# A change to a kernel

A Trainium2 kernel in raw Bass for eight cores. Each change is traced through the code before it is run; then its result is given, and at the end why.

## The inputs

From the reference program:

~~~python
kernel_name = 'mk_xattn_ffn_d1_seqx_r2_7c7620'
~~~

The reference program's inputs, by name, type and shape, before any split over the cores:

~~~text
x: float32 [4, 2048, 512]
ctx_1024: float32 [4, 77, 512]
fside_Bx16xSxS2_0: float32 [4, 16, 2048, 77]
L0_xattn_wq_w: float32 [512, 512]
L0_xattn_wk_w: float32 [512, 512]
L0_xattn_wv_w: float32 [512, 512]
L0_xattn_proj_w: float32 [512, 512]
L0_xattn_proj_b: float32 [512]
L0_ffn_w_fc: float32 [2048, 512]
L0_ffn_b_fc: float32 [2048]
L0_ffn_w_proj: float32 [512, 2048]
L0_ffn_b_proj: float32 [512]
~~~

## The kernel

This version passes the check below. Parts that the changes do not touch are left out, as marked.

~~~python
from contextlib import ExitStack
import numpy as np
import concourse.bass as bass
from concourse import mybir
ALU = mybir.AluOpType
ACT = mybir.ActivationFunctionType
AX_X = mybir.AxisListType.X
F32 = mybir.dt.float32
F32R = mybir.dt.float32r
BF16 = mybir.dt.bfloat16
I32 = mybir.dt.int32
CORES = 8
P = 128
# ... lines 14 to 20 left out
def at_least(eng, sem, value):
    if value > 0:
        eng.wait_ge(sem, value)
def xattn_ffn(nc, x, ctx_t, bias, wq, wk, wv, wp, proj_b, w_fc, b_fc, w_proj, b_proj, out, b_scratch):
    S, D = x.shape
    KEYS = ctx_t.shape[1]
    F = w_fc.shape[0]
    DC, FC = D // P, F // P
    HD = D // HEADS
    HG = P // HD
    G = HEADS // HG
    GK = HG * KEYS
# ... lines 33 to 36 left out
    PR = -(-HK // NPT)
# ... lines 38 to 44 left out
    TILES = S // P
    QT = 4
    NB, XB = F // BLOCK, D // BLOCK
    B_FC, B_PROJ, B_OUT, BS = 0, F // D, F // D + 1, F // D + 2
    BR = BS * D // P
    WCH = F // D
    WCHUNKS = 2 * (F // (WCH * P))
    assert TILES == 2 * QT and G == 4 and WCH == 4 and HG * HD == P and WCHUNKS == 8
    stack = ExitStack()
    with stack:
# ... lines 55 to 63 left out
        ident_bf = sb("ident_bf", [P, P], BF16)
        wq_hi = sb("wq_hi", [P, DC, D], F32R)
        wq_lo = sb("wq_lo", [P, DC, D], F32R)
        wp_hi = sb("wp_hi", [P, DC, D], F32R)
        wp_lo = sb("wp_lo", [P, DC, D], F32R)
        wfc_t = sb("wfc_t", [P, F // P, DC, P], BF16)
        wpj_t = sb("wpj_t", [P, FC, D], BF16)
# ... lines 71 to 75 left out
        x_all = sb("x_all", [P, TILES, D], F32)
        ones = sb("ones", [P, P], BF16)
        pick = sb("pick", [P, 2, P], BF16)
        b_rows = sb("b_rows", [P, 2, D], BF16)
        ctx_sb = sb("ctx_sb", [P, DC, KEYS], F32)
        v_rows = sb("v_rows", [P, HH, 2, VD], F32)
        bias_in = sb("bias_in", [P, 2, SC], F32)
        xn = sb("xn", [P, QT, D], F32)
        xn_hi = sb("xn_hi", [P, DC, QT * P], F32R)
        xn_lo = sb("xn_lo", [P, DC, QT * P], F32R)
        q_hi = sb("q_hi", [P, 2, G, QT * P], F32R)
        q_lo_first = sb("q_lo_first", [P, G, QT, P], F32R)
        prob = sb("prob", [P, 2, SC], F32)
        o_rows = sb("o_rows", [P, D], F32)
# ... lines 90 to 100 left out
        hid = sb("hid", [P, 2, F], F32)
        hq = sb("hq", [P, 2, F], BF16)
# ... lines 103 to 116 left out
        wk_raw, wv_raw = raw_fc[:, 0:DC, :], raw_fc[:, DC:, :]
# ... lines 118 to 122 left out
        hq_t = prob[:].rearrange("p a b -> p (a b)")[:, 0:F].bitcast(BF16).rearrange("p (s c n) -> p s c n", s=2, c=FC)
        xn2 = xn[:, 0:2, :]
        hid_slot = [hid[:, 0, :], hid[:, 1, :], pairs[:, 0:F]]
        xq = xn[:, 2, :].bitcast(BF16).rearrange("p (s d) -> p s d", s=2)
        xq_t = xn[:, 3, :].bitcast(BF16).rearrange("p (s c n) -> p s c n", s=2, c=DC)
        psum = stack.enter_context(nc.psum_tensor("psum", [P, 8 * 512], F32))
        banks = psum[:].rearrange("p (b n) -> p b n", b=8)
        bank = [banks[:, b, :] for b in range(8)]
        TP_BANKS, AV_BANK, TO_BANK, PJ_BANK = (5, 4), 6, 4, 5
# ... lines 132 to 138 stand in the diff
        ident_zero, ident_ready, zeroed = sem("ident_zero"), sem("ident_ready"), sem("zeroed")
        x_loaded = [sem(f"x_loaded{t}") for t in range(TILES)]
        wq_loaded = [sem(f"wq_loaded{i}") for i in range(2)]
        wk_loaded, wv_loaded, wp_loaded = sem("wk_loaded"), sem("wv_loaded"), sem("wp_loaded")
        ctx_loaded, b_loaded = sem("ctx_loaded"), sem("b_loaded")
        b_hi_ready, b_rest_ready, b_mid_ready = sem("b_hi_ready"), sem("b_rest_ready"), sem("b_mid_ready")
        ones_ready, pick_zeroed = sem("ones_ready"), sem("pick_zeroed")
        b_lo_ready, b_stored, b_rows_ready = sem("b_lo_ready"), sem("b_stored"), sem("b_rows_ready")
# ... lines 147 to 159 left out
        x2_ready = sem("x2_ready")
# ... lines 161 to 164 left out
        ln2_stats, ln2_moments, ln2_ve, ln2_rstd = sem("ln2_stats"), sem("ln2_moments"), sem("ln2_ve"), sem("ln2_rstd")
        ln2_scales = sem("ln2_scales")
        xn2_ready, x_amax, x_exp, x_mag = sem("xn2_ready"), sem("x_amax"), sem("x_exp"), sem("x_mag")
        x_sum_pool = sem("x_sum_pool")
        x_sum, xq_ready, t3_done, xq_t_ready = sem("x_sum"), sem("xq_ready"), sem("t3_done"), sem("xq_t_ready")
        u_done, gelu_ready = sem("u_done"), sem("gelu_ready")
        h_amax, h_exp, h_mag, h_sum = sem("h_amax"), sem("h_exp"), sem("h_mag"), sem("h_sum")
        hq_ready, t4_done, hq_t_ready = sem("hq_ready"), sem("t4_done"), sem("hq_t_ready")
# ... lines 173 to 181 stand in the diff
            first = U_PAIRS[(2 * t + hf) % 3][0]
            return banks[:, first:first + 2, :].rearrange("p b n -> p (b n)")
        def u_bank(t, k):
            return bank[U_PAIRS[(2 * t + k // 2) % 3][k % 2]]
        runs = []
        for c in range(NPT):
            i = STARTS[c] if c == 0 else STARTS[c - 1] + PR
            while i < STARTS[c] + PR:
# ... lines 190 to 195 left out
        def _(sp):
            def load_x(t):
                sp.dma_start(x_all[:, t, :], x[t * P:(t + 1) * P, :]).then_inc(x_loaded[t], 16)
            def load_weight(dst, src, loaded):
                sp.dma_start(dst, src.rearrange("(r p) d -> p r d", p=P)).then_inc(loaded, 16)
            def load_b(src, first, n):
                rows = slice(first * (D // P), (first + n) * (D // P))
                sp.dma_start(b_raw[rows], src.rearrange("(r n) -> r n", n=P)).then_inc(b_loaded, 16)
            def place_b():
# ... lines 205 to 208 left out
                slots = [(k, 0, B_FC + k) for k in range(F // D)] + [(0, 1, B_PROJ), (1, 1, B_OUT)]
                for i, side, k in slots:
                    sp.dma_start(b_rows[i * HD:i * HD + 3, side, :], b_scratch[:, k * D:(k + 1) * D]).then_inc(b_rows_ready, 16)
            def load_bias(t):
                at_least(sp, biased, 2 * (t - 1))
                sp.dma_start(bias_in[:, t % 2, :], bias[t * P:(t + 1) * P, :]).then_inc(bias_loaded[t % 2], 16)
            def load_chunk(c, hf):
                at_least(sp, wchunk_q, 2 * (c - 2) + hf + 1)
                half = slice(hf * (F // 2), (hf + 1) * (F // 2))
                if c < WCHUNKS // 2:
                    first = (c * WCH + hf * (WCH // 2)) * P
                    src = w_fc[first:first + F // D // 2 * P, :].rearrange("(r p) d -> p r d", p=P)
                    dst = hid[:, c % 2, half].rearrange("p (r d) -> p r d", r=WCH // 2)
                else:
                    r = c - WCHUNKS // 2
                    src, dst = w_proj[r * P:(r + 1) * P, half], hid[:, c % 2, half]
                sp.dma_start(dst, src).then_inc(wchunk_loaded[c % 2][hf], 16)
            def transpose_chunk(c, hf):
                sp.wait_ge(wchunk_q, 2 * c + hf + 1)
                if c < WCHUNKS // 2:
                    sp.wait_ge(v_done, 1)
                    first = c * WCH + hf * (WCH // 2)
                    dst = wfc_t[:, first:first + WCH // 2].rearrange("p r k m -> p (r k) m")
                else:
                    sp.wait_ge(wp_lo_ready, 1)
                    r = c - WCHUNKS // 2
                    dst = wpj_t[:, hf * (FC // 2):(hf + 1) * (FC // 2), r * P:(r + 1) * P]
                sp.dma_start_transpose(dst, hq[:, c % 2, hf * (F // 2):(hf + 1) * (F // 2)]
                                       ).then_inc(wchunk_out[c % 2][hf], 16)
            def place_values():
                sp.wait_ge(v_rows_ready, 1)
# ... lines 240 to 258 stand in the diff
            load_bias(1)
            load_chunk(1, 0)
            load_chunk(1, 1)
# ... lines 262 to 275 stand in the diff
                    sp.wait_ge(hq_ready, 4 * t + 2 * hf + 2)
                    sp.dma_start_transpose(hq_t[:, t % 2, hf * (FC // 2):(hf + 1) * (FC // 2), :],
                                           hq[:, t % 2, hf * (F // 2):(hf + 1) * (F // 2)]
                                           ).then_inc(hq_t_landed[t % 2][hf], 16)
            def store(t):
                sp.wait_ge(y_ready, t + 1)
                sp.dma_start(out[t * P:(t + 1) * P, :], x_all[:, t, :]).then_inc(y_stored, 16)
            sp.wait_ge(t2_done, G * TILES)
# ... lines 284 to 291 left out
        def _(pool):
# ... lines 293 to 296 left out
            nc.gpsimd.memset(ident_bf[:], 0.0).then_inc(ident_zero, 1)
            pool.wait_ge(ident_zero, 2)
            for m in (ident, ident_bf):
                nc.gpsimd.affine_select(out=m[:], in_=m[:], compare_op=ALU.not_equal, fill=1.0, base=0,
                                        pattern=[[-1, P]], channel_multiplier=1).then_inc(ident_ready, 1)
            def rstd1(pair):
                tiles = slice(pair * 2, (pair + 1) * 2)
                pool.wait_ge(ln1_moments, (pair + 1) * 2)
                nc.gpsimd.tensor_tensor(ve1[:, tiles], mv1[:, tiles, 1], eps[:], ALU.add).then_inc(ln1_ve, 1)
                pool.wait_ge(ln1_ve, pair + 1)
                nc.gpsimd.tensor_tensor(rs1[:, tiles], ve1[:, tiles], neg_half[:], ALU.pow).then_inc(ln1_rstd, 1)
# ... lines 308 to 311 left out
            def quantize_weights(c):
                pool.wait_ge(wchunk_mag, c + 1)
                for hf in range(2):
                    half = slice(hf * (F // 2), (hf + 1) * (F // 2))
                    w = by_block(hid[:, c % 2, half], NB // 2)
                    magic = spread(hmag[:, c % 2, hf * (NB // 2):(hf + 1) * (NB // 2)], NB // 2, BLOCK)
                    nc.gpsimd.tensor_tensor(w, w, magic, ALU.add).then_inc(wchunk_sum, 1)
                    at_least(pool, wchunk_out[c % 2][hf], 16 * (c // 2))
                    pool.wait_ge(wchunk_sum, 2 * c + hf + 1)
                    nc.gpsimd.tensor_tensor(by_block(hq[:, c % 2, half], NB // 2), w, magic,
                                            ALU.subtract).then_inc(wchunk_q, 1)
# ... lines 323 to 331 left out
            def rstd2(t):
                col = slice(t, t + 1)
# ... lines 334 to 340 left out
            def quantize_x(t):
                if t < DVE_X:
                    pool.wait_ge(x_sum, t + 1)
                else:
                    rows = by_block(xn2[:, t % 2, :], XB)
                    pool.wait_ge(x_mag, t + 1)
                    nc.gpsimd.tensor_tensor(rows, rows, spread(xmag[:, t % 2, :], XB, BLOCK), ALU.add).then_inc(x_sum_pool, 1)
                    pool.wait_ge(x_sum_pool, t - DVE_X + 1)
                at_least(pool, t3_done, t - 1)
                nc.gpsimd.tensor_tensor(by_block(xq[:, t % 2, :], XB), by_block(xn2[:, t % 2, :], XB),
                                        spread(xmag[:, t % 2, :], XB, BLOCK), ALU.subtract).then_inc(xq_ready, 1)
# ... lines 352 to 361 left out
            for side in range(2):
                nc.gpsimd.memset(pick[side * HD:side * HD + 3, side, :], 1.0).then_inc(ones_ready, 1)
            split_b()
            rstd1(2)
            rstd1(3)
            place_values()
            quantize_weights(0)
            pool.wait_ge(wp_hi_ready, 1)
# ... lines 370 to 381 stand in the diff
                else:
                    pool.wait_ge(wchunk_out[t][hf], 16 * (WCHUNKS // 2))
                for k in (2 * hf, 2 * hf + 1):
                    pool.wait_ge(h_sum, 4 * t + k + 1)
                    part = slice(k * D, (k + 1) * D)
                    nc.gpsimd.tensor_tensor(by_block(hq[:, t % 2, part], XB), by_block(hid_slot[t % 3][:, part], XB),
                                            spread(hmag[:, t % 2, k * XB:(k + 1) * XB], XB, BLOCK),
                                            ALU.subtract).then_inc(hq_ready, 1)
            quantize_hidden(0, 0)
            for t in range(1, TILES):
# ... lines 392 to 398 stand in the diff
        @block.scalar
        def _(act):
            def evacuate_xn(t):
                act.wait_ge(t1_done, t + 1)
                at_least(act, q_done, t // QT * G)
                cols = slice(t % QT * P, (t % QT + 1) * P)
                nc.scalar.copy(xn_hi[:, :, cols], bank[T1_BANKS[t]].rearrange("p (c n) -> p c n", c=DC)
                               ).then_inc(xn_hi_ready, 1)
            def evacuate_q(half, g, b):
                act.wait_ge(q_done, half * G + g + 1)
                nc.scalar.copy(q_hi[:, half, g, :], bank[b]).then_inc(q_hi_ready, 1)
            def exponentials(t, first, groups):
                for g in range(first, first + groups):
                    act.wait_ge(max_ready, 2 * t + g // 2 + 1)
                    for h in range(g * HG, (g + 1) * HG):
                        part = prob[:, t % 2, h * KEYS:(h + 1) * KEYS]
                        last = nc.scalar.activation(part, part, ACT.Exp, bias=nmx[:, t % 2, h:h + 1])
                    last.then_inc(exp_ready, 1)
            def evacuate_probs(t, g):
                if g == 0:
                    at_least(act, av_done, 2 * t)
                act.wait_ge(t2_done, G * t + g + 1)
                pieces = PIECES[g % 2]
                nc.scalar.copy(prob_t[0:PR, g // 2, pieces[0]:pieces[-1] + 1, :].rearrange("p c n -> p (c n)"),
                               bank[TP_BANKS[g % 2]][0:PR, 0:len(pieces) * P]).then_inc(prob_t_ready, 1)
            def evacuate_o(t):
                act.wait_ge(to_done, t + 1)
                at_least(act, pj_done, t)
                nc.scalar.copy(o_hi[:].rearrange("p a b -> p (a b)"), bank[TO_BANK]).then_inc(o_hi_ready, 1)
            def normalize2(t):
                act.wait_ge(ln2_scales, t + 1)
                at_least(act, xq_ready, t - 1)
                nc.scalar.activation(xn2[:, t % 2, :], x_all[:, t, :], ACT.Identity, bias=nmr2[:, t:t + 1],
                                     scale=rs2[:, t:t + 1]).then_inc(xn2_ready, 1)
            def evacuate_xq(t):
                act.wait_ge(t3_done, t + 1)
                at_least(act, u_done, 4 * (t - 1))
                nc.scalar.copy(xq_t[:, t % 2].rearrange("p a b -> p (a b)"),
                               bank[T3_BANKS[t]].bitcast(BF16)[:, 0:D]).then_inc(xq_t_ready, 1)
            def gelu(t, k):
                act.wait_ge(u_done, 4 * t + k + 1)
                nc.scalar.activation(u_bank(t, k), u_bank(t, k), ACT.Gelu).then_inc(gelu_ready, 1)
            def evacuate_hq(t, hf):
                act.wait_ge(t4_done, hf + 1)
                at_least(act, d_done, t - 1)
                nc.scalar.copy(hq_t[:, t % 2, hf * (FC // 2):(hf + 1) * (FC // 2), :].rearrange("p a b -> p (a b)"),
                               bank[T4_BANKS[hf]].bitcast(BF16)).then_inc(hq_t_ready, 1)
            def upper_wq(i):
                part = slice(i * (D // 2), (i + 1) * (D // 2))
                act.wait_ge(wq_loaded[i], 16)
                nc.scalar.copy(wq_hi[:, :, part], wq_raw[:, :, part]).then_inc(wq_hi_ready, 1)
            for t in range(QT):
# ... lines 451 to 454 left out
            for h in range(HG):
                rows = slice(h * HD, (h + 1) * HD)
                nc.scalar.mul(keys_hi[rows, :, h * KEYS:(h + 1) * KEYS],
                              bank[K_BANK][rows, 0:GK].rearrange("p (g k) -> p g k", g=G),
# ... lines 459 to 464 left out
            nc.scalar.copy(v_rows[0:KEYS, :, :, 0:HD], bank[V_BANK][0:KEYS, :].rearrange("k (f h d) -> k h f d", f=2, h=HH)
# ... lines 466 to 470 left out
            for t in range(QT, TILES):
# ... lines 472 to 474 left out
            for t in range(TILES):
                last, more = t == TILES - 1, t + 1 < TILES
# ... lines 477 to 480 left out
                elif t == 1:
                    exponentials(t, 3, 1)
                elif last:
                    gelu(0, 0)
                    gelu(0, 1)
                evacuate_probs(t, 2)
                if last:
                    gelu(0, 2)
                evacuate_probs(t, 3)
                if last:
                    gelu(0, 3)
                if more:
# ... lines 493 to 516 stand in the diff
                if t + 1 < TILES:
                    evacuate_xq(t + 1)
                gelu(t, 2)
                gelu(t, 3)
            for hf in range(2):
                evacuate_hq(TILES - 1, hf)
        @block.vector
        def _(dve):
            def moments1(pair):
                tiles = (2 * pair, 2 * pair + 1)
                for t in tiles:
                    dve.wait_ge(x_loaded[t], 16)
                    nc.vector.bn_stats(st1[:, t, :], x_all[:, t, :]).then_inc(ln1_stats, 1)
                for t in tiles:
                    dve.wait_ge(ln1_stats, t + 1)
                    nc.vector.bn_aggr(mv1[:, t, :], st1[:, t, :]).then_inc(ln1_moments, 1)
            def normalize1(t):
                dve.wait_ge(ln1_rstd, t // 2 + 1)
                at_least(dve, t1_done, t - QT + 1)
                nc.vector.tensor_scalar(xn[:, t % QT, :], x_all[:, t, :], mv1[:, t, 0:1], rs1[:, t:t + 1],
                                        ALU.subtract, ALU.mult).then_inc(xn_ready, 1)
            def lower_xn(t):
                cols = slice(t % QT * P, (t % QT + 1) * P)
                dve.wait_ge(xn_hi_ready, t + 1)
                nc.vector.tensor_tensor(xn_lo[:, :, cols], bank[T1_BANKS[t]].rearrange("p (c n) -> p c n", c=DC),
                                        xn_hi[:, :, cols].bitcast(F32), ALU.subtract).then_inc(xn_lo_ready, 1)
            def lower_wq(i):
                part = slice(i * (D // 2), (i + 1) * (D // 2))
# ... lines 545 to 547 left out
            def lower_q(half, g, b):
                dve.wait_ge(q_hi_ready, half * G + g + 1)
                nc.vector.tensor_tensor(q_lo[half][:, g], bank[b].rearrange("p (t n) -> p t n", n=P),
                                        q_hi[:, half, g, :].bitcast(F32).rearrange("p (t n) -> p t n", n=P),
                                        ALU.subtract).then_inc(q_lo_ready, 1)
            def bias_added(t, hf):
                cols = slice(hf * HH * KEYS, (hf + 1) * HH * KEYS)
                dve.wait_ge(bias_loaded[t % 2], 16 * (t // 2 + 1))
                dve.wait_ge(s_done, 2 * t + hf + 1)
                at_least(dve, t2_done, G * (t - 1))
# ... lines 558 to 561 left out
            def maxima(t, hf):
                cols = slice(hf * HH * KEYS, (hf + 1) * HH * KEYS)
# ... lines 564 to 567 left out
            def normalize_o(t):
                dve.wait_ge(av_done, 2 * t + 2)
                sums = rz[:].rearrange("p (b h) -> p b h", b=2)
                nc.vector.reciprocal(sums, av[:, :, :, HD]).then_inc(rz_ready, 1)
                dve.wait_ge(rz_ready, t + 1)
                at_least(dve, to_done, t)
                if t == 0:
                    dve.wait_ge(b_stored, 16)
                nc.vector.tensor_tensor(o_rows[:].rearrange("p (b h d) -> p b h d", b=2, h=HH), av[:, :, :, 0:HD],
                                        sums.unsqueeze(3).to_broadcast([P, 2, HH, HD]), ALU.mult).then_inc(o_ready, 1)
            def lower_o(t):
                dve.wait_ge(o_hi_ready, t + 1)
                nc.vector.tensor_tensor(o_lo[:].rearrange("p a b -> p (a b)"), bank[TO_BANK],
                                        o_hi[:].rearrange("p a b -> p (a b)").bitcast(F32),
                                        ALU.subtract).then_inc(o_lo_ready, 1)
            def residual(t):
                dve.wait_ge(pj_done, t + 1)
                nc.vector.tensor_tensor(x_all[:, t, :], bank[PJ_BANK], x_all[:, t, :], ALU.add).then_inc(x2_ready, 1)
            def weight_maxima(c, hf):
                half = slice(hf * (F // 2), (hf + 1) * (F // 2))
                dve.wait_ge(wchunk_loaded[c % 2][hf], 16 * (c // 2 + 1))
                nc.vector.tensor_reduce(ham[:, hf * (NB // 2):(hf + 1) * (NB // 2)], by_block(hid[:, c % 2, half], NB // 2),
                                        AX_X, ALU.max, apply_absolute_value=True).then_inc(wchunk_amax, 1)
            def scale_weights(c):
                dve.wait_ge(wchunk_amax, 2 * c + 2)
                nc.vector.tensor_scalar(hexp, ham[:].bitcast(I32), EXPONENT, None,
                                        ALU.bitwise_and).then_inc(wchunk_exp, 1)
                dve.wait_ge(wchunk_exp, c + 1)
                at_least(dve, wchunk_q, 2 * (c - 1))
                nc.vector.tensor_scalar(hmag[:, c % 2, :], ham[:], TINY, MAGIC,
                                        ALU.max, ALU.mult).then_inc(wchunk_mag, 1)
            def stats2(t):
                dve.wait_ge(x2_ready, t + 1)
# ... lines 601 to 606 left out
            def maxima_x(t):
                dve.wait_ge(xn2_ready, t + 1)
                nc.vector.tensor_reduce(x_maxima(t), by_block(xn2[:, t % 2, :], XB), AX_X, ALU.max,
                                        apply_absolute_value=True).then_inc(x_amax, 1)
            def exponents_x(t):
                dve.wait_ge(x_amax, t + 1)
                bits = x_maxima(t).bitcast(I32)
                nc.vector.tensor_scalar(bits, bits, EXPONENT, None, ALU.bitwise_and).then_inc(x_exp, 1)
            def constants_x(t):
                dve.wait_ge(x_exp, t + 1)
                nc.vector.tensor_scalar(xmag[:, t % 2, :], x_maxima(t), TINY, MAGIC, ALU.max,
                                        ALU.mult).then_inc(x_mag, 1)
            def sums_x(t):
                dve.wait_ge(x_mag, t + 1)
                rows = by_block(xn2[:, t % 2, :], XB)
                nc.vector.tensor_tensor(rows, rows, spread(xmag[:, t % 2, :], XB, BLOCK), ALU.add).then_inc(x_sum, 1)
            def h_maxima(t, hf):
                half = slice(hf * (NB // 2), (hf + 1) * (NB // 2))
                return ham[:, half] if t < AM_FIRST else ham_late[:, half]
            def maxima_h(t, hf):
# ... lines 627 to 636 stand in the diff
                at_least(dve, hq_ready, 4 * (t - 2) + 2 * hf + 2)
                nc.vector.tensor_scalar(hmag[:, t % 2, hf * (NB // 2):(hf + 1) * (NB // 2)], h_maxima(t, hf), TINY, MAGIC,
                                        ALU.max, ALU.mult).then_inc(h_mag, 1)
            def sums_h(t, k):
                dve.wait_ge(h_mag, 2 * t + k // 2 + 1)
# ... lines 642 to 651 stand in the diff
            for pair in range(QT // 2):
                moments1(pair)
            for t in range(QT):
                normalize1(t)
            for t in range(QT):
                lower_xn(t)
            lower_wq(0)
            for pair in range(QT // 2, QT):
# ... lines 660 to 662 left out
            for h in range(HG):
                rows, cols = slice(h * HD, (h + 1) * HD), slice(h * KEYS, (h + 1) * KEYS)
                dve.wait_ge(keys_hi_ready, h + 1)
                nc.vector.scalar_tensor_tensor(keys_lo[rows, :, cols],
                                               bank[K_BANK][rows, 0:GK].rearrange("p (g k) -> p g k", g=G),
# ... lines 668 to 671 left out
            for t in range(QT, TILES):
# ... lines 673 to 675 left out
            for hf in range(2):
                weight_maxima(0, hf)
            lower_q(0, 2, 2)
            scale_weights(0)
            lower_q(0, 3, 3)
            lower_xn(QT)
            lower_xn(QT + 1)
            bias_added(0, 1)
# ... lines 684 to 691 stand in the diff
                    maxima(t + 1, 0)
                    bias_added(t + 1, 1)
# ... lines 694 to 758 stand in the diff
        def _(pe):
            def transpose_xn(t):
                pe.wait_ge(xn_ready, t + 1)
                for c in range(DC):
                    last = nc.tensor.transpose(bank[T1_BANKS[t]][:, c * P:(c + 1) * P], xn[:, t % QT, c * P:(c + 1) * P], ident[:])
                last.then_inc(t1_done, 1)
            def queries(half, g, b):
                pe.wait_ge(xn_hi_ready, (half + 1) * QT)
                if half == 0:
                    pe.wait_ge(xn_lo_ready, g + 1)
                out_rows = slice(g * P, (g + 1) * P)
                for c in range(DC):
                    nc.tensor.matmul(bank[b], wq_hi[:, c, out_rows], xn_hi[:, c, :], start=c == 0, stop=False)
                pe.wait_ge(xn_lo_ready, (half + 1) * QT)
                for c in range(DC):
                    nc.tensor.matmul(bank[b], wq_hi[:, c, out_rows], xn_lo[:, c, :], start=False, stop=False)
                if half == 0:
                    pe.wait_ge(wq_lo_ready, g * 2 // G + 1)
                for c in range(DC):
                    last = nc.tensor.matmul(bank[b], wq_lo[:, c, out_rows], xn_hi[:, c, :], start=False, stop=c == DC - 1)
                last.then_inc(q_done, 1)
            def scores(t, hf):
                half, i = t // QT, t % QT
                rows = slice(i * P, (i + 1) * P)
                at_least(pe, biased, 2 * (t - 1) + hf + 1)
                pe.wait_ge(q_lo_ready, 2 * G if half else 2 * hf + 2 if t == 0 else G if t < 3 else G + 2)
                for g in (2 * hf, 2 * hf + 1):
                    dst = bank[g][:, 0:GK]
                    nc.tensor.matmul(dst, q_hi[:, half, g, rows], keys_hi[:, g, :], start=True, stop=False)
                    nc.tensor.matmul(dst, q_hi[:, half, g, rows], keys_lo[:, g, :], start=False, stop=False)
                    last = nc.tensor.matmul(dst, q_lo[half][:, g, i], keys_hi[:, g, :], start=False, stop=True)
                last.then_inc(s_done, 1)
            def transpose_probs(t, g):
                pe.wait_ge(exp_ready, G * t + g + 1)
                if g == 0:
                    at_least(pe, x2_ready, t - 1)
                elif g == 1:
                    at_least(pe, o_lo_ready, t)
                else:
                    pe.wait_ge(prob_t_ready, G * t + g - 1)
                for i, c in enumerate(PIECES[g % 2]):
                    first = g // 2 * HK + STARTS[c]
                    last = nc.tensor.transpose(bank[TP_BANKS[g % 2]][0:PR, i * P:(i + 1) * P],
                                               prob[:, t % 2, first:first + PR], ident[:])
                last.then_inc(t2_done, 1)
            def products(t, g):
                if g == 0:
                    at_least(pe, o_ready, t)
                pe.wait_ge(prob_t_ready, G * t + g + 1)
                for c in PIECES[g % 2]:
                    heads = slice(FIRST_HEAD[c] * VD, (FIRST_HEAD[c] + HEADS_IN[c]) * VD)
                    last = nc.tensor.matmul(bank[AV_BANK + g // 2][:, heads], prob_t[0:PR, g // 2, c, :],
                                            vals[0:PR, c, 0:HEADS_IN[c], g // 2, :],
                                            start=c == 0, stop=c == NPT - 1, skip_group_check=True)
                if g % 2:
                    last.then_inc(av_done, 1)
            def transpose_o(t):
                pe.wait_ge(o_ready, t + 1)
                for g in range(G):
                    last = nc.tensor.transpose(bank[TO_BANK][:, g * P:(g + 1) * P], o_rows[:, g * P:(g + 1) * P], ident[:])
                last.then_inc(to_done, 1)
            def project_upper(t):
                pe.wait_ge(o_hi_ready, t + 1)
                at_least(pe, x2_ready, t)
                nc.tensor.matmul(bank[PJ_BANK], pick[:, 0, :], b_rows[:, 1, :], start=True, stop=False)
                for g in range(G):
                    nc.tensor.matmul(bank[PJ_BANK], o_hi[:, g, :], wp_hi[:, g, :], start=False, stop=False)
                    nc.tensor.matmul(bank[PJ_BANK], o_hi[:, g, :], wp_lo[:, g, :], start=False, stop=False)
            def project_lower(t):
                pe.wait_ge(o_lo_ready, t + 1)
                for g in range(G):
                    last = nc.tensor.matmul(bank[PJ_BANK], o_lo[:, g, :], wp_hi[:, g, :], start=False, stop=g == G - 1)
                last.then_inc(pj_done, 1)
            def transpose_xq(t):
# ... lines 833 to 845 stand in the diff
            def hidden(t, k):
                for c in range(DC):
                    last = nc.tensor.matmul(u_bank(t, k), xq_t[:, t % 2, c, :], wfc_t[:, k * WCH:(k + 1) * WCH, c, :],
                                            start=False, stop=c == DC - 1)
                last.then_inc(u_done, 1)
            def transpose_hq(t, hf):
                pe.wait_ge(hq_ready, 4 * t + 2 * hf + 2)
                for i in range(FC // 2):
                    m = hf * (FC // 2) + i
                    last = nc.tensor.transpose(bank[T4_BANKS[hf]].bitcast(BF16)[:, i * P:(i + 1) * P],
                                               hq[:, t % 2, m * P:(m + 1) * P], ident_bf[:])
                last.then_inc(t4_done, 1)
            def second_product(t, hf):
# ... lines 859 to 862 left out
                if hf == 0:
                    at_least(pe, y_ready, t if t < TILES - 2 else TILES - 2 if t == TILES - 1 else 0)
                    nc.tensor.matmul(bank[D_BANKS[t]], pick[:, 1, :], b_rows[:, 1, :], start=True, stop=False)
                if t < TILES - 1:
                    pe.wait_ge(hq_t_landed[t % 2][hf], 16 * (t // 2 + 1))
                else:
                    pe.wait_ge(hq_t_ready, hf + 1)
                for c in range(hf * (FC // 2), (hf + 1) * (FC // 2)):
                    last = nc.tensor.matmul(bank[D_BANKS[t]], hq_t[:, t % 2, c, :], wpj_t[:, c, :],
                                            start=False, stop=c == FC - 1)
                if hf == 1:
                    last.then_inc(d_done, 1)
# ... lines 875 to 880 stand in the diff
                for c in range(DC):
# ... lines 882 to 889 stand in the diff
            pe.wait_ge(wv_loaded, 16)
            for c in range(DC):
                last = nc.tensor.matmul(bank[V_BANK][0:KEYS, :], ctx_sb[:, c, :], wv_raw[:, c, :],
                                        start=c == 0, stop=c == DC - 1)
            last.then_inc(v_done, 1)
            pe.wait_ge(keys_lo_ready, HG)
            scores(0, 0)
# ... lines 897 to 900 left out
            transpose_xn(QT)
            transpose_xn(QT + 1)
            pe.wait_ge(v_rows_ready, 1)
            transpose_xn(QT + 2)
            transpose_xn(QT + 3)
            scores(0, 1)
            scores(1, 0)
            pe.wait_ge(xn_lo_ready, QT + 2)
            transpose_probs(0, 0)
            transpose_probs(0, 1)
# ... lines 911 to 916 stand in the diff
                if t == 0:
                    pe.wait_ge(vals_placed, 16 * len(runs[0::2]))
                    pe.wait_ge(vals_placed_pool, 16 * len(runs[1::2]))
                    pe.wait_ge(xn_lo_ready, TILES)
                elif t + 1 < TILES:
                    scores(t + 1, 1)
                    transpose_probs(t, 1)
                else:
                    pe.wait_ge(biased, 2 * TILES)
# ... lines 926 to 933 stand in the diff
                    transpose_probs(t, 1)
                    hidden(0, 2)
                    hidden(0, 3)
                products(t, 0)
                if t == 0:
                    products(t, 1)
                transpose_probs(t, 2)
                transpose_probs(t, 3)
                if t >= 1:
                    products(t, 1)
                products(t, 2)
# ... lines 945 to 952 stand in the diff
                    pe.wait_ge(wp_lo_ready, 1)
                    pe.wait_ge(b_rows_ready, 6 * 16)
# ... lines 955 to 967 stand in the diff
                if t == 1:
                    project_upper(TILES - 1)
# ... lines 970 to 975 stand in the diff
                    pe.wait_ge(xq_t_ready, t + 2)
                if t >= 2:
                    second_product(t - 2, 0)
                    second_product(t - 2, 1)
            pe.wait_ge(h_sum, 4 * (TILES - 1))
            second_product(TILES - 2, 0)
            transpose_hq(TILES - 1, 0)
# ... lines 983 to 994 left out
def kernel(x, ctx_1024, fside_Bx16xSxS2_0, L0_xattn_wq_w, L0_xattn_wk_w, L0_xattn_wv_w, L0_xattn_proj_w,
# ... lines 996 to 1001 left out
    whole = {"wq": np.asarray(L0_xattn_wq_w).T, "wk": np.asarray(L0_xattn_wk_w).T,
             "wv": np.asarray(L0_xattn_wv_w).T, "wp": np.asarray(L0_xattn_proj_w).T,
             "proj_b": L0_xattn_proj_b, "w_fc": L0_ffn_w_fc, "b_fc": L0_ffn_b_fc,
             "w_proj": L0_ffn_w_proj, "b_proj": L0_ffn_b_proj}
    whole = {name: np.ascontiguousarray(a) for name, a in whole.items()}
    maps = []
    for core in range(CORES):
        b, part = core // parts, slice(core % parts * rows, (core % parts + 1) * rows)
        maps.append({"x": np.ascontiguousarray(x[b, part]), "ctx_t": np.ascontiguousarray(ctx[b].T),
                     "bias": np.ascontiguousarray(bias[b, :, part].transpose(1, 0, 2).reshape(rows, -1)), **whole})
    order = ["x", "ctx_t", "bias", "wq", "wk", "wv", "wp", "proj_b", "w_fc", "b_fc", "w_proj", "b_proj"]
# ... lines 1013 to 1015 left out
~~~

## The check

Each version is built for the chip and then run in the instruction-level simulator with its race detector on. The run must end, and the outputs must be finite and agree with the reference within bounds. A version can fail by a data race, a semaphore race, a deadlock, NaN or inf, wrong values, a read of memory that it has not written, or a refusal by the build. The simulator fills memory that was never written with NaN and refuses most reads of bytes that still belong to an earlier tile.

## Change 1, to the kernel above

~~~diff
--- before.py
+++ after.py
@@ -132,7 +132,8 @@
         K_BANK, V_BANK = 4, 6
         T1_BANKS = (0, 1, 2, 3, 4, 5, 6, 7)
         U_PAIRS, AM_BANK = ((0, 1), (2, 3), (6, 7)), 5
-        T3_BANKS, D_BANKS, T4_BANKS = (0,) + (4,) * (TILES - 1), (4,) * (TILES - 2) + (2, 4), (3, 0)
+        D_BANKS, T4_BANKS = (4,) * (TILES - 2) + (2, 4), (3, 0)
+        T3_BANKS = (0, 0) + (4,) * (TILES - 2)
         ham_late = bank[AM_BANK][:, 0:NB]
         xam_late = bank[AM_BANK][:, NB:NB + XB]
         av = banks[:, AV_BANK:AV_BANK + 2, 0:2 * GV].rearrange("p b (h v) -> p b h v", v=VD)
@@ -173,9 +174,10 @@
         hq_t_landed = [[sem(f"hq_t_landed{i}_{hf}") for hf in range(2)] for i in range(2)]
         d_done, y_ready, y_stored = sem("d_done"), sem("y_ready"), sem("y_stored")
         Q_AT = {1: (0, 1), 2: (2, 3)}
-        WQ_AT = {1: (2,), 2: (3, 4), 3: (5,), 4: (6,), 5: (7,)}
-        NORM_AT = {4: (0,), 5: (1,)}
-        PREP_AT = {6: (0, 1), 7: (2,)}
+        WQ_AT = {0: 2, 1: 3, 2: 4, 3: 5, 4: 6, 5: 7}
+        NORM_AT = {3: 0, 4: 1, 5: 2, 6: 3}
+        PREP_AT = {4: 0, 5: 1, 6: 2, 7: 3}
+        T3_AT = {5: 0, 6: 1}
         WARM_UP = 48
         DVE_X, AM_FIRST = 3, 2
         def u_pair(t, hf):
@@ -240,19 +242,19 @@
                 sp.wait_ge(zeroed, 7)
                 for c, r, k, n, h, slot in runs[0::2]:
                     sp.dma_start(vals[r:r + n, c, slot], v_rows[k:k + n, h]).then_inc(vals_placed, 16)
-            load_weight(ctx_sb[:], ctx_t, ctx_loaded)
-            load_weight(wk_raw, wk, wk_loaded)
             for t in range(QT):
                 load_x(t)
+            load_weight(ctx_sb[:], ctx_t, ctx_loaded)
+            load_b(b_fc, B_FC, F // D)
+            load_b(proj_b, B_PROJ, 1)
+            load_b(b_proj, B_OUT, 1)
+            load_weight(wk_raw, wk, wk_loaded)
             for i in range(2):
                 part = slice(i * (D // 2), (i + 1) * (D // 2))
                 load_weight(wq_raw[:, :, part], wq[:, part], wq_loaded[i])
-            load_weight(wv_raw, wv, wv_loaded)
-            load_b(b_fc, B_FC, F // D)
-            load_b(proj_b, B_PROJ, 1)
-            load_b(b_proj, B_OUT, 1)
             for t in range(QT, TILES):
                 load_x(t)
+            load_weight(wv_raw, wv, wv_loaded)
             load_bias(0)
             load_chunk(0, 0)
             load_chunk(0, 1)
@@ -262,14 +264,13 @@
             load_weight(wp_raw, wp, wp_loaded)
             place_values()
             place_b()
-            load_bias(2)
             for c in range(WCHUNKS):
                 for hf in range(2):
                     if c + 2 < WCHUNKS:
                         load_chunk(c + 2, hf)
                     transpose_chunk(c, hf)
-                if c + 3 < TILES:
-                    load_bias(c + 3)
+                if c + 2 < TILES:
+                    load_bias(c + 2)
             def transpose_hidden(t):
                 at_least(sp, d_done, t - 1)
                 for hf in range(2):
@@ -370,12 +371,12 @@
             nc.gpsimd.tensor_tensor(wp_lo[:], wp_raw, wp_hi[:].bitcast(F32), ALU.subtract).then_inc(wp_lo_ready, 1)
             quantize_weights(1)
             for t in range(TILES):
-                for s in PREP_AT.get(t, ()):
-                    quantize_x(s)
-                for c in WQ_AT.get(t, ()):
-                    quantize_weights(c)
                 if t >= 2:
                     rstd2(t - 2)
+                if t in PREP_AT:
+                    quantize_x(PREP_AT[t])
+                if t in WQ_AT:
+                    quantize_weights(WQ_AT[t])
             def quantize_hidden(t, hf):
                 if t >= 2:
                     pool.wait_ge(hq_t_landed[t % 2][hf], 16 * (t // 2))
@@ -392,7 +393,7 @@
                 quantize_hidden(t - 1, 1)
                 if t <= 2:
                     rstd2(TILES - 3 + t)
-                if t + 2 < TILES:
+                if 2 <= t < TILES - 2:
                     quantize_x(t + 2)
                 quantize_hidden(t, 0)
             quantize_hidden(TILES - 1, 1)
@@ -493,24 +494,22 @@
                     exponentials(t + 1, 0, 2)
                 for g in Q_AT.get(t, ()):
                     evacuate_q(1, g, g % 2)
-                if last:
-                    evacuate_xq(1)
                 if t == 0:
                     evacuate_o(t)
                 if more:
                     exponentials(t + 1, 2, 1)
-                for s in NORM_AT.get(t, ()):
-                    normalize2(s)
-                if t == TILES - 2:
-                    evacuate_xq(0)
+                if t in T3_AT:
+                    evacuate_xq(T3_AT[t])
+                if t in NORM_AT and t < TILES - 3:
+                    normalize2(NORM_AT[t])
                 if t >= 1:
                     evacuate_o(t)
                 if 1 <= t < TILES - 1:
                     exponentials(t + 1, 3, 1)
-                if t == TILES - 2:
-                    normalize2(2)
+                if t in NORM_AT and t >= TILES - 3:
+                    normalize2(NORM_AT[t])
             for t in range(1, TILES):
-                if t + 2 < TILES:
+                if 2 <= t < TILES - 2:
                     normalize2(t + 2)
                 gelu(t, 0)
                 gelu(t, 1)
@@ -627,10 +626,11 @@
                 dve.wait_ge(gelu_ready, 4 * t + 2 * hf + 2)
                 nc.vector.tensor_reduce(h_maxima(t, hf), by_block(u_pair(t, hf), NB // 2), AX_X, ALU.max,
                                         apply_absolute_value=True).then_inc(h_amax, 1)
-            def constants_h(t, hf):
+            def exponents_h(t, hf):
                 dve.wait_ge(h_amax, 2 * t + hf + 1)
                 bits = h_maxima(t, hf).bitcast(I32)
                 nc.vector.tensor_scalar(bits, bits, EXPONENT, None, ALU.bitwise_and).then_inc(h_exp, 1)
+            def constants_h(t, hf):
                 dve.wait_ge(h_exp, 2 * t + hf + 1)
                 if t < 2:
                     dve.wait_ge(wchunk_q, 2 * (WCHUNKS - 1 + t))
@@ -642,10 +642,6 @@
                 at_least(dve, hq_ready, 4 * (t - 2))
                 nc.vector.tensor_tensor(by_block(hid_slot[t % 3][:, k * D:(k + 1) * D], XB), by_block(u_bank(t, k), XB),
                                         spread(hmag[:, t % 2, k * XB:(k + 1) * XB], XB, BLOCK), ALU.add).then_inc(h_sum, 1)
-            def sums_half(t, hf):
-                constants_h(t, hf)
-                sums_h(t, 2 * hf)
-                sums_h(t, 2 * hf + 1)
             def result(t):
                 dve.wait_ge(d_done, t + 1)
                 nc.vector.tensor_tensor(x_all[:, t, :], bank[D_BANKS[t]], x_all[:, t, :], ALU.add).then_inc(y_ready, 1)
@@ -684,8 +680,12 @@
             lower_xn(QT + 2)
             maxima(0, 1)
             lower_xn(QT + 3)
+            weight_maxima(1, 0)
+            weight_maxima(1, 1)
+            scale_weights(1)
             for t in range(TILES):
-                if t + 1 < TILES:
+                last = t == TILES - 1
+                if not last:
                     bias_added(t + 1, 0)
                     if t >= 2:
                         stats2(t - 2)
@@ -694,65 +694,66 @@
                     if t >= 2:
                         moments2(t - 2)
                     maxima(t + 1, 1)
-                    if t == 0:
-                        weight_maxima(1, 0)
-                        normalize_o(t)
-                        weight_maxima(1, 1)
-                        scale_weights(1)
-                else:
+                elif last:
                     stats2(t - 2)
                     moments2(t - 2)
-                tiles = PREP_AT.get(t, ())
-                for step in (maxima_x, exponents_x, constants_x, sums_x):
-                    for s in tiles[:1]:
-                        step(s)
-                if t == TILES - 1:
+                if t in PREP_AT:
+                    s = PREP_AT[t]
+                    maxima_x(s)
+                    exponents_x(s)
+                    constants_x(s)
+                    if s < DVE_X:
+                        sums_x(s)
+                if last:
                     maxima_h(0, 0)
-                *early, late = WQ_AT.get(t, (None,))
-                for c in early:
-                    weight_maxima(c, 0)
-                    weight_maxima(c, 1)
-                    scale_weights(c)
-                if late and not early:
-                    weight_maxima(late, 0)
-                if t >= 1:
-                    normalize_o(t)
-                if late:
-                    if early:
-                        weight_maxima(late, 0)
-                    weight_maxima(late, 1)
-                if late:
-                    scale_weights(late)
+                    exponents_h(0, 0)
+                    constants_h(0, 0)
+                    sums_h(0, 0)
+                    sums_h(0, 1)
+                if t in WQ_AT:
+                    weight_maxima(WQ_AT[t], 0)
+                normalize_o(t)
+                if t in WQ_AT:
+                    weight_maxima(WQ_AT[t], 1)
+                    scale_weights(WQ_AT[t])
                 for g in Q_AT.get(t, ()):
                     lower_q(1, g, g % 2)
-                if t == TILES - 1:
-                    sums_half(0, 0)
+                if last:
+                    maxima_h(0, 1)
+                    exponents_h(0, 1)
+                    constants_h(0, 1)
+                    sums_h(0, 2)
+                    sums_h(0, 3)
                 if t >= 1:
                     residual(t - 1)
                 lower_o(t)
-                if t == TILES - 1:
-                    maxima_h(0, 1)
-                    sums_half(0, 1)
-                for step in (maxima_x, exponents_x, constants_x, sums_x):
-                    for s in tiles[1:]:
-                        step(s)
             stats2(TILES - 2)
             moments2(TILES - 2)
             for t in range(1, TILES):
+                prep = 2 <= t < TILES - 2
                 if t >= 3:
                     result(t - 3)
-                if t + 2 < TILES:
+                if prep:
                     maxima_x(t + 2)
                     exponents_x(t + 2)
+                maxima_h(t, 0)
+                if prep:
                     constants_x(t + 2)
-                maxima_h(t, 0)
-                sums_half(t, 0)
+                exponents_h(t, 0)
+                constants_h(t, 0)
+                sums_h(t, 0)
                 if t == 1:
+                    sums_h(t, 1)
                     residual(TILES - 1)
                     stats2(TILES - 1)
                     moments2(TILES - 1)
                 maxima_h(t, 1)
-                sums_half(t, 1)
+                if t > 1:
+                    sums_h(t, 1)
+                exponents_h(t, 1)
+                constants_h(t, 1)
+                sums_h(t, 2)
+                sums_h(t, 3)
             for t in range(TILES - 3, TILES):
                 result(t)
         @block.tensor
@@ -833,13 +834,13 @@
                 pe.wait_ge(xq_ready, t + 1)
                 at_least(pe, xq_t_ready, t)
                 at_least(pe, y_ready, t - 3)
+                dst = bank[T3_BANKS[t]].bitcast(BF16)[:, 0:D]
                 for c in range(DC):
-                    last = nc.tensor.transpose(bank[T3_BANKS[t]].bitcast(BF16)[:, c * P:(c + 1) * P],
-                                               xq[:, t % 2, c * P:(c + 1) * P], ident_bf[:])
+                    last = nc.tensor.transpose(dst[:, c * P:(c + 1) * P], xq[:, t % 2, c * P:(c + 1) * P], ident_bf[:])
                 last.then_inc(t3_done, 1)
-            def start_hidden(t):
-                at_least(pe, h_sum, 4 * (t - 1) + 2)
-                for k in range(4):
+            def start_hidden(t, halves):
+                at_least(pe, h_sum, 4 * (t - 1) + 2 * max(halves))
+                for k in range(2 * min(halves), 2 * max(halves) + 2):
                     rows = slice(k * HD, (k + 1) * HD)
                     nc.tensor.matmul(u_bank(t, k), ones[rows, :], b_rows[rows, 0, :], start=True, stop=False,
                                      tile_position=(k * HD, 0))
@@ -875,6 +876,8 @@
             pe.wait_ge(ident_ready, 2)
             for i in range(WARM_UP):
                 nc.tensor.transpose(bank[V_BANK].bitcast(BF16)[:, 0:P], ident_bf[:], ident_bf[:])
+            for t in range(QT):
+                transpose_xn(t)
             pe.wait_ge(ctx_loaded, 16)
             pe.wait_ge(wk_loaded, 16)
             for g in range(G):
@@ -882,8 +885,6 @@
                     last = nc.tensor.matmul(bank[K_BANK][:, g * KEYS:(g + 1) * KEYS], wk_raw[:, c, g * P:(g + 1) * P],
                                             ctx_sb[:, c, :], start=c == 0, stop=c == DC - 1)
             last.then_inc(k_done, 1)
-            for t in range(QT):
-                transpose_xn(t)
             pe.wait_ge(wq_hi_ready, 1)
             queries(0, 0, 0)
             queries(0, 1, 1)
@@ -911,6 +912,8 @@
             scores(1, 1)
             for t in range(TILES):
                 if t >= 1:
+                    if t == TILES - 2:
+                        pe.wait_ge(xq_t_ready, 1)
                     if t + 1 < TILES:
                         scores(t + 1, 0)
                         transpose_probs(t, 0)
@@ -926,8 +929,8 @@
                     for i in range(2):
                         for hf in range(2):
                             pe.wait_ge(wchunk_out[i][hf], 16 * (WCHUNKS // 4))
-                    pe.wait_ge(xq_t_ready, 1)
-                    start_hidden(0)
+                    pe.wait_ge(xq_t_ready, 2)
+                    start_hidden(0, (0, 1))
                     hidden(0, 0)
                     transpose_probs(t, 0)
                     hidden(0, 1)
@@ -945,8 +948,8 @@
                 products(t, 3)
                 if t + 1 < TILES:
                     pe.wait_ge(biased, 2 * (t + 2))
-                else:
-                    transpose_xq(1)
+                if t in T3_AT:
+                    transpose_xq(T3_AT[t])
                 for g in Q_AT.get(t, ()):
                     queries(1, g, g % 2)
                 if t >= 1:
@@ -955,13 +958,9 @@
                     pe.wait_ge(ones_ready, 3)
                     project_upper(t - 1)
                     project_lower(t - 1)
-                if t == TILES - 2:
-                    transpose_xq(0)
-                elif t == TILES - 1:
-                    pe.wait_ge(xq_t_ready, 2)
                 transpose_o(t)
             for t in range(1, TILES):
-                start_hidden(t)
+                start_hidden(t, (0,) if t <= 2 else (0, 1))
                 pe.wait_ge(xq_t_ready, t + 1)
                 hidden(t, 0)
                 hidden(t, 1)
@@ -970,6 +969,8 @@
                     project_lower(TILES - 1)
                 if t + 1 < TILES:
                     transpose_xq(t + 1)
+                if t <= 2:
+                    start_hidden(t, (1,))
                 hidden(t, 2)
                 hidden(t, 3)
                 if t + 1 < TILES:
~~~

### Trace

1. Hunks in order.
- T3_BANKS becomes (0,0,4,4,4,4,4,4).
- WQ_AT moves weight chunks 2..7 to tiles 0..5; NORM_AT, PREP_AT and T3_AT give one tile per entry.
- sp: x first, b earlier, wv after the second x half, bias(2) loaded inside the chunk loop.
- pool: per tile rstd2, quantize_x, quantize_weights; the later quantize_x runs for 2 <= t < 6.
- act: evacuate_xq by T3_AT, normalize2 by NORM_AT, the rest for 2 <= t < 6.
- dve: constants_h is split, weight chunk 1 is hoisted, loops are reordered.
- pe: start_hidden(t, halves), transpose_xn before the keys, transpose_xq by T3_AT.

2. Count of prepared tiles. PREP_AT covers s = 0..3 at t = 4..7, and the second loop covers t + 2 = 4..7. On pool `quantize_x`, on act `normalize2` and on dve `maxima_x` each give 8 in order. DVE_X = 3: s = 0,1,2 take sums_x on DVE, and s = 3 takes pool's branch with x_mag >= 4 and x_sum_pool >= 1. Later t = 4..7 call no sums_x; pool sums them. The counts agree.

3. Pool order against rstd2. At t, pool runs rstd2(t-2), quantize_x(t-4), then quantize_weights(t+2). normalize2(s) needs ln2_scales >= s+1. On act, normalize2(0) is at t = 3; stats2 and moments2 of 0 come on DVE at t = 2, after residual(0) at t = 1. Pool rstd2(0) at t = 2 precedes quantize_weights(4) and follows quantize_weights(3), whose chunk DVE scales at t = 1. At t = 7 DVE does stats2(5), with residual(5) at t = 6. rstd2(5) on pool is at t = 7, and rstd2(6), rstd2(7) are in the later loop at t = 1, 2. Act needs normalize2(3) at t = 6, so rstd2(3), on pool at t = 5. No reversal.

4. Hidden-chunk loading. Does DVE's weight_maxima(2) at t = 0 wait on something behind it? Chunk 2 loads on `at_least(sp, wchunk_q, 2 * (c - 2) + hf + 1)`, so it needs quantize_weights(0), which pool runs after place_values and before wp_hi_ready. scale_weights(2) waits wchunk_q >= 2. Pool's quantize_weights(1) needs wchunk_mag >= 2, now from the hoisted scale_weights(1), which waits on chunk 1's load and wchunk_q >= 0. But sp reaches load_chunk(2,0) only after `place_values()` and `place_b()`. place_values waits v_rows_ready (act) and zeroed 7; place_b's lines are left out. The hoisted chunk-1 maxima need load_chunk(1), which sp issues before place_values, behind load_bias(1), whose wait is biased >= 0. No cycle there.

5. ham reuse. weight_maxima(1) writes `ham` after scale_weights(0) on the same DVE queue; `hexp` also follows. maxima_h(0,·) writes ham at t = 7, after scale_weights(7) at t = 5. Between each pair DVE waits for a `biased` count that one of its own later instructions raises: 2 in maxima(0,1), 15 in maxima(7,0).

6. sp bias loads. In the chunk loop at c, load_bias(c+2) waits biased >= 2(c+1); c = 0 asks biased >= 2, that is bias_added(0,·), done early in DVE's prologue. c = 1 asks biased >= 4, done at t = 0. But load_bias(2) now stands after transpose_chunk(0) and chunk 2 and 3 steps: at c = 0 sp issues load_chunk(2,0), transpose_chunk(0,0), load_chunk(2,1), transpose_chunk(0,1), then load_bias(2). DVE t = 0: bias_added(1,·), maxima, weight_maxima(2) (loaded), normalize_o(0). DVE t = 1 starts with bias_added(2,0), needing load_bias(2): present. At c = 1, sp's load_chunk(3,hf) needs wchunk_q >= 3, 4, the work of quantize_weights(1). Then load_bias(3) serves DVE t = 2. At c = 2, load_chunk(4) needs wchunk_q 5, 6: quantize_weights(2), pool t = 0, from DVE t = 0. load_bias(4) serves DVE t = 3. c = 5 gives load_bias(7), after transpose_chunk(5) with wchunk_q >= 12: chunk 5, whose DVE part is t = 3, while bias 7 is wanted at t = 6. transpose_chunk(4+) also waits wp_lo_ready, which pool issues before. Everything holds.

7. Loads order. wk_raw and wv_raw lie in raw_fc, in disjoint slices. wv now loads after load_x(4..7) on one queue; v_done on PE waits wv_loaded 16. Could b_raw's earlier load hit a live buffer? Its declaration is left out; no wait guarded it before either, and normalize_o(0) waits b_stored for the o_rows overlap. b_raw is written before any o_rows use.

8. PE transposes before keys. transpose_xn(0..3) use banks 0..3; K_BANK is 4 and the warm-up writes bank 6. `xn_ready` needs only x and pool's rstd1. Act's prologue for t in range(QT) has lines left out; evacuate_xn needs t1_done, now earlier. DVE's normalize1 and lower_xn stand before keys_lo. Fine.

9. T3 bank 0 in the main loop. transpose_xq(0) at PE t = 5 writes bank 0, after `pe.wait_ge(biased, 2 * (t + 2))` = 14, meaning bias_added(6,·) has read the scores in banks 0..3. Next, scores(7,0) writes bank 0 at t = 6: its guard is biased >= 11+..., plus the added `pe.wait_ge(xq_t_ready, 1)` at t == TILES - 2 = 6, so act has read bank 0. transpose_xq(1) at t = 6 follows biased >= 16, so scores 7 are read. start_hidden(0) at t = 7 writes banks 0..3 after xq_t_ready >= 2. T3 stays closed. The order on act: evacuate_xq(0) at t = 5, (1) at t = 6.

10. Deadlock question at t = 5. transpose_xq(0) waits xq_ready >= 1: pool quantize_x(0) at t = 4 waits x_sum 1, from DVE t = 4 sums_x(0), after xn2_ready from act normalize2(0) at t = 3. Act t = 3 order: exponentials(4,2,1), normalize2(0), evacuate_o(3), fine. At pool t = 4, rstd2(2) waits moments2(2) on DVE, at t = 4 before the prep. moments2(2) needs residual(2), at DVE t = 3. Good. xq_ready >= 2: normalize2(1) at act t = 4, DVE t = 5, pool t = 5, needed at PE t = 6. normalize2(2) at act t = 5 (not t < 5, so the later site), waits `xq_ready, t - 1` = 1: available. It writes xn2 slot 0 after quantize_x(0) read it. normalize2(3) at act t = 6 waits xq_ready 2. quantize_x(2) waits t3_done 1 (PE t = 5); pool t = 6. quantize_x(3) at pool t = 7 waits t3_done 2 (PE t = 6).
xn slots: xn2 aliases `xn`; its last first-half reader, transpose_xn(7), ran in PE's prologue; act's normalize2(0) follows transitively.

11. DVE at t = 7. maxima_x(3) needs normalize2(3) at act t = 6 end: rs2 scales 4 come from pool t = 5. Then maxima_h(0,0) waits gelu_ready 2; act t = 7 does gelu(0,0), gelu(0,1) before evacuate_probs(7,2). PE issues hidden(0,0), hidden(0,1) needing start_hidden with xq_t_ready 2. Now constants_h(0,0) waits `wchunk_q, 2 * (WCHUNKS - 1 + t)` = 14, pool's quantize_weights(6) at t = 4; done without DVE t = 7. sums_h(0,0), (0,1) write hid slot 0, chunk 6 being slot 0. maxima_h(0,1) stands after normalize_o(7) and before residual(6) and lower_o(7). It needs gelu 4, hence hidden(0,3). PE issues that before products(7,·), with no wait on residual(6). transpose_probs(7,0) waits x2_ready >= 6, residual(5) at DVE t = 6. Act gelu(0,3) follows evacuate_probs(7,3), t2_done. transpose_probs(7,1) waits o_lo_ready 7, lower_o(6) at DVE t = 6. normalize_o(7) waits av_done 16, from products(7,3): products need prob_t_ready and o_ready 7. No residual(6) is needed. Closed.

12. U pairs in the second loop. u pair index (2t+hf)%3: t = 1 takes pairs (6,7) and (0,1); t = 2 takes (2,3),(6,7). start_hidden(1,(0,)): h_sum >= 4·0 + 0 = 0, writing pair (6,7). Readers of 6,7 were normalize_o(7) on av; PE's transpose_o(7) waited o_ready 8. Good. start_hidden(1,(1,)) waits h_sum >= 2 and writes pair (0,1), where u(0, 0..1) lived: sums 0,1 done. T3_BANKS[2] = 4. For t = 2, half 0 writes pair (2,3), used by u(0,2..3): it needs h_sum >= 4, but the wait is `4 * (t - 1) + 2 * max(halves)` = 4 + 0 = 4. Right. Half 1 writes (6,7), u(1,0..1): wait 6. Right. For t >= 3 it is 4(t-1)+2: half 0 holds pair of (t-2, hf 1), half 1 that of (t-1, hf 0). Right, given h_sum order.

13. h_sum order and t = 1 deadlock. DVE t = 1: maxima_h(1,0), sums_h(1,0), sums_h(1,1), residual(7), stats2(7), moments2(7), maxima_h(1,1). PE t = 1: hidden(1,0), (1,1), project_upper(7), project_lower(7), transpose_xq(2), start_hidden(1,(1,)). project_upper(7) needs x2_ready 7 (residual(6)) and o_hi_ready 8. transpose_xq(2) needs xq_ready 3, pool t = 6, and writes bank 4, TO_BANK: was lower_o(7) finished reading it? project_lower waits o_lo_ready 8 before. Bank 4 is safe. PJ bank 5 against ham_late = bank 5: AM_FIRST = 2, first written at DVE t = 2, after residual(7) on DVE.

14. x_maxima late in bank 5, AM_BANK: its selector is left out. maxima_x(4) is first called at DVE t = 2, after residual(7) waited pj_done 8. maxima_x(3), now in the main loop at t = 7, was formerly in the second loop at t = 1 (t+2 = 3), before residual(7) there too; the threshold is unseen, so nothing is claimed. DVE waits: exponents_x then maxima_h, constants_x waits x_exp. Fine.

15. Bank 4 later. transpose_xq(t) shares bank 4 with D_BANKS 0..5. T3 for 3: xq_t_ready 3, y_ready 0 at PE t = 2. second_product(0) at t = 2 stands after `pe.wait_ge(xq_t_ready, t + 2)` = 4: T3 of 3 is read. transpose_xq(4) at PE t = 3 waits y_ready 1: result(0) on DVE at t = 3, first in the loop. d_done 1 came at PE t = 2. Good. Does maxima_x(t+2) at DVE t = 2 (tile 4) need act normalize2(4), waiting xq_ready 3 and scales 5: yes, present. Pool second loop t = 2: quantize_x(4) waits t3_done 3 from PE t = 1. Tile 4 sits behind quantize_hidden(1,1) on pool, needing DVE t = 1 only. PE t = 3 needs xq_ready 5; no cycle.

16. Pool rstd2(7) at t = 2 precedes quantize_x(4); act normalize2(7) is at t = 5. rstd2(6) at t = 1 comes after quantize_hidden(0,1), and moments2(6) is in DVE before the loop. Fine.

17. Weighing: waits count consistently and each re-timed bank use is guarded. The riskiest new access is transpose_xq(0) into bank 0 between scores 6 and 7, closed by `pe.wait_ge(xq_t_ready, 1)` at t == TILES - 2. What remains is the unseen x_maxima selector and place_b. The forecast is a pass.

Verdict before the run: it passes the check (chance of passing: 76 in 100).

### Result

The version passed the check. It also gave the right result on a Trainium2 chip.

## Why change 1 passed

A near version failed with a data race:

~~~text
PsumBankConflict: PSUM bank conflict (core 0): DVE WRITE(psum) and the earlier PE WRITE(psum) both use PSUM bank 5, partitions 0-31, and nothing orders them: the earlier instruction is PE instruction #654 and engine DVE is only synchronized with PE instructions through #640.
Prior Instruction I-2476 :  PE Matmult out=[dt.bfloat16@psum_set+5760:[[8192, 128], [1, 128]]] in=[dt.bfloat16@ident_bf_set:[[128, 128], [1, 128]], dt.bfloat16@xn_set+2944:[[4096, 128], [1, 128]]] start_tensor_calc=True stop_tensor_calc=True is_transpose=True tile_size=(128, 128) tile_position=(0, 0)  update:S[t3_done]++1
[cut]
~~~

From that version to this one:

~~~diff
--- before.py
+++ after.py
@@ -134,6 +134,5 @@
         U_PAIRS, AM_BANK = ((0, 1), (2, 3), (6, 7)), 5
         D_BANKS, T4_BANKS = (4,) * (TILES - 2) + (2, 4), (3, 0)
-        T3_BANKS = (0, 0, 4) + (AM_BANK,) * (TILES - 3)
-        T3_COLS = slice(D // 2, D // 2 + D)
+        T3_BANKS = (0, 0) + (4,) * (TILES - 2)
         ham_late = bank[AM_BANK][:, 0:NB]
         xam_late = bank[AM_BANK][:, NB:NB + XB]
@@ -437,5 +436,5 @@
                 at_least(act, u_done, 4 * (t - 1))
                 nc.scalar.copy(xq_t[:, t % 2].rearrange("p a b -> p (a b)"),
-                               bank[T3_BANKS[t]].bitcast(BF16)[:, T3_COLS]).then_inc(xq_t_ready, 1)
+                               bank[T3_BANKS[t]].bitcast(BF16)[:, 0:D]).then_inc(xq_t_ready, 1)
             def gelu(t, k):
                 act.wait_ge(u_done, 4 * t + k + 1)
@@ -835,7 +834,6 @@
                 pe.wait_ge(xq_ready, t + 1)
                 at_least(pe, xq_t_ready, t)
-                if T3_BANKS[t] == PJ_BANK:
-                    pe.wait_ge(x2_ready, TILES)
-                dst = bank[T3_BANKS[t]].bitcast(BF16)[:, T3_COLS]
+                at_least(pe, y_ready, t - 3)
+                dst = bank[T3_BANKS[t]].bitcast(BF16)[:, 0:D]
                 for c in range(DC):
                     last = nc.tensor.transpose(dst[:, c * P:(c + 1) * P], xq[:, t % 2, c * P:(c + 1) * P], ident_bf[:])
~~~

The tightest place is the reuse of PSUM bank 4 in the second loop: T3 for tiles 2..7, D for tiles 0..5 and 7, and DVE's `result` all use it.

Three lines keep it ordered up to `transpose_xq(7)`; after that the `y_ready` wait in `second_product` orders D of tiles 5 and 7 behind the earlier `result`. `at_least(pe, y_ready, t - 3)` makes `transpose_xq(4)` wait for y_ready 1, so `result(0)` has read D. PE's wait on `xq_t_ready, t + 2` precedes `second_product(t - 2, 0)`, so ACT has read T3. `result` waits `d_done, t + 1`, an increment of a later PE instruction. For tile 2, `project_lower(7)` waits o_lo_ready 8 first.

The near version put T3 of tiles 3..7 in AM_BANK, 5, at other columns. That is where DVE writes `ham_late` and `xam_late`. Its `pe.wait_ge(x2_ready, TILES)` orders only the end of `residual`; no wait holds all of DVE's later statistics behind the transpose: `maxima_x(t + 2)` waits for `xn2_ready`, which does not follow `transpose_xq(t + 1)`. The message says DVE was synchronized with PE only through #640, while the transpose is #654. Its offsets give chunk c = 3 of an odd tile, at byte 1280 of bank 5. The DVE instruction is cut; likely a `ham_late` or `xam_late` write.

The rule is in the message and the Trainium skill's PSUM page: two engines on one bank and quadrant need ordering, disjoint columns included. T3 in bank 4 removes that pair. The near version on a chip: not run.

The trace in hindsight. The forecast was right. Step 15 decided it: y_ready 1, xq_t_ready 4 and d_done order bank 4, and step 13 covers tile 2. Step 15 lists D in bank 4 only for "0..5"; D_BANKS[7] is 4 too, which the wait for xq_t_ready 8 and `second_product`'s own wait for y_ready 6 cover.

One number is false. Step 9: the guard of `scores(7,0)` is "biased >= 11+..."; it is 2 * (7 - 1) + 0 + 1 = 13. The step's finding stands on the added `xq_t_ready` wait. Step 6 first puts `load_bias(2)` after "chunk 2 and 3 steps"; only chunk 2 is loaded before it, as that step's own list shows, and chunk 3 follows at c = 1. In step 10 the last reader of the two slots of `xn2` is `transpose_xn(5)`; `transpose_xn(7)` reads slot 3, and the finding stands.

Step 17 names bank 0 as riskiest; the near failure lay in where T3 sat later. Step 7 on `b_raw` and step 14 on `x_maxima` rest on left-out lines; the pass settles both doubts for the simulator.

To carry over. When a transpose output moves to another PSUM bank, list every other engine that touches that bank and quadrant, at any column, and find for each of its later accesses the wait that orders it behind the transpose, and for each of its earlier accesses the wait that holds the transpose behind it.
